# Reordering the hand-over from the projection phase to the scan phase: early load of the first dt/u block, gate transposes before the last projection, and earlier Gelu tiles in the first group

A Trainium2 kernel in raw Bass, reviewed for correctness before it was run.

## The reference

~~~python
import numpy as np
import jax
import jax.numpy as jnp
def _softmax(x, axis=-1):
    return jax.nn.softmax(x, axis=axis)
def _gelu(x):
    return jax.nn.gelu(x, approximate=True)
def _silu(x):
    return jax.nn.silu(x)
def _sigmoid(x):
    return jax.nn.sigmoid(x)
def _layernorm(x, axis=-1, eps=1e-05):
    m = jnp.mean(x, axis=axis, keepdims=True)
    v = jnp.var(x, axis=axis, keepdims=True)
    return (x - m) / jnp.sqrt(v + eps)
def _scatter_add(tgt, idx, src, axis=0):
    return tgt.at[idx].add(src)
def _segment_sum(src, seg, n):
    return jax.ops.segment_sum(src, seg, n)
kernel_name = 'mk_recurrent_d1_jaxref_r8_3d9e85'
def setup_inputs(seed: int=0):
    np.random.seed(seed)
    _w = jnp.asarray
    def _L0_attn_setup():
        import jax, jax.numpy as jnp
        import numpy as np
        from jax import lax
        D_MODEL = 128
        D_STATE = 64
        D_CONV = 4
        EXPAND = 2
        D_INNER = D_MODEL * EXPAND
        BATCH = 2
        T = 128
        EPS = 1e-05
        key = jax.random.key(seed)
        ks = jax.random.split(key, 8)
        s = 0.02
        return {'x': jax.random.normal(ks[0], (BATCH, T, D_MODEL), jnp.float32), 'norm_w': jnp.ones((D_MODEL,), jnp.float32), 'norm_b': jnp.zeros((D_MODEL,), jnp.float32), 'Win': jax.random.normal(ks[1], (D_MODEL, 2 * D_INNER), jnp.float32) * s, 'conv_w': jax.random.normal(ks[2], (D_INNER, 1, D_CONV), jnp.float32) * s, 'conv_b': jnp.zeros((D_INNER,), jnp.float32), 'dt_w': jax.random.normal(ks[3], (D_INNER, D_INNER), jnp.float32) * s, 'dt_b': jnp.zeros((D_INNER,), jnp.float32), 'A_log': jnp.broadcast_to(jnp.log(jnp.arange(1, D_STATE + 1, dtype=jnp.float32))[None, :], (D_INNER, D_STATE)).copy(), 'D': jnp.ones((D_INNER,), jnp.float32), 'Bp': jax.random.normal(ks[4], (D_INNER, D_STATE), jnp.float32) * s, 'Cp': jax.random.normal(ks[5], (D_INNER, D_STATE), jnp.float32) * s, 'Wout': jax.random.normal(ks[6], (D_INNER, D_MODEL), jnp.float32) * s}
    _L0_attn_in = _L0_attn_setup()
    def _L0_ffn_setup():
        import jax, jax.numpy as jnp
        import numpy as np
        B, T, C = (2, 128, 128)
        H = 512
        E_R, E_S, K = (8, 2, 2)
        def _rmsnorm(x, g):
            eps = jnp.finfo(x.dtype).eps
            return x * jax.lax.rsqrt(jnp.mean(x * x, axis=-1, keepdims=True) + eps) * g
        def _experts_mlp(x, g, W1, b1, W2, b2):
            xn = _rmsnorm(x, g)
            h = jnp.einsum('btc,ech->bteh', xn, W1) + b1
            h = jax.nn.gelu(h, approximate=False)
            return jnp.einsum('bteh,ehc->btec', h, W2) + b2
        key = jax.random.key(seed)
        ks = jax.random.split(key, 12)
        s = 0.02
        return {'u': jax.random.normal(ks[0], (B, T, C), dtype=jnp.float32), 'g_shared': jnp.ones((C,), jnp.float32), 'W1_s': jax.random.normal(ks[1], (E_S, C, H), jnp.float32) * s, 'b1_s': jax.random.normal(ks[2], (E_S, H), jnp.float32) * s, 'W2_s': jax.random.normal(ks[3], (E_S, H, C), jnp.float32) * s, 'b2_s': jax.random.normal(ks[4], (E_S, C), jnp.float32) * s, 'g_routed': jnp.ones((C,), jnp.float32), 'W1_r': jax.random.normal(ks[5], (E_R, C, H), jnp.float32) * s, 'b1_r': jax.random.normal(ks[6], (E_R, H), jnp.float32) * s, 'W2_r': jax.random.normal(ks[7], (E_R, H, C), jnp.float32) * s, 'b2_r': jax.random.normal(ks[8], (E_R, C), jnp.float32) * s, 'centroids': jax.random.normal(ks[9], (C, E_R), jnp.float32) * s}
    _L0_ffn_in = _L0_ffn_setup()
    _d = {'L0_attn_x': _L0_attn_in['x'], 'L0_attn_norm_w': _L0_attn_in['norm_w'], 'L0_attn_norm_b': _L0_attn_in['norm_b'], 'L0_attn_Win': _L0_attn_in['Win'], 'L0_attn_conv_w': _L0_attn_in['conv_w'], 'L0_attn_conv_b': _L0_attn_in['conv_b'], 'L0_attn_dt_w': _L0_attn_in['dt_w'], 'L0_attn_dt_b': _L0_attn_in['dt_b'], 'L0_attn_A_log': _L0_attn_in['A_log'], 'L0_attn_D': _L0_attn_in['D'], 'L0_attn_Bp': _L0_attn_in['Bp'], 'L0_attn_Cp': _L0_attn_in['Cp'], 'L0_attn_Wout': _L0_attn_in['Wout'], 'L0_ffn_g_shared': _L0_ffn_in['g_shared'], 'L0_ffn_W1_s': _L0_ffn_in['W1_s'], 'L0_ffn_b1_s': _L0_ffn_in['b1_s'], 'L0_ffn_W2_s': _L0_ffn_in['W2_s'], 'L0_ffn_b2_s': _L0_ffn_in['b2_s'], 'L0_ffn_g_routed': _L0_ffn_in['g_routed'], 'L0_ffn_W1_r': _L0_ffn_in['W1_r'], 'L0_ffn_b1_r': _L0_ffn_in['b1_r'], 'L0_ffn_W2_r': _L0_ffn_in['W2_r'], 'L0_ffn_b2_r': _L0_ffn_in['b2_r'], 'L0_ffn_centroids': _L0_ffn_in['centroids']}
    _x0 = _d['L0_attn_x']
    _d['L0_attn_x'] = jax.random.normal(jax.random.fold_in(jax.random.key(seed), 1), (8, 512, 128), dtype=_x0.dtype)
    del _x0
    return _d
def reference(L0_attn_x, L0_attn_norm_w, L0_attn_norm_b, L0_attn_Win, L0_attn_conv_w, L0_attn_conv_b, L0_attn_dt_w, L0_attn_dt_b, L0_attn_A_log, L0_attn_D, L0_attn_Bp, L0_attn_Cp, L0_attn_Wout, L0_ffn_g_shared, L0_ffn_W1_s, L0_ffn_b1_s, L0_ffn_W2_s, L0_ffn_b2_s, L0_ffn_g_routed, L0_ffn_W1_r, L0_ffn_b1_r, L0_ffn_W2_r, L0_ffn_b2_r, L0_ffn_centroids):
    def _L0_attn_ref(x, norm_w, norm_b, Win, conv_w, conv_b, dt_w, dt_b, A_log, D, Bp, Cp, Wout):
        import jax, jax.numpy as jnp
        import numpy as np
        from jax import lax
        D_MODEL = 128
        D_STATE = 64
        D_CONV = 4
        EXPAND = 2
        D_INNER = D_MODEL * EXPAND
        BATCH = 2
        T = 128
        EPS = 1e-05
        B_sz, T_len, _ = x.shape
        mu = jnp.mean(x, -1, keepdims=True)
        var = jnp.mean(jnp.square(x - mu), -1, keepdims=True)
        h = (x - mu) * lax.rsqrt(var + EPS) * norm_w + norm_b
        xz = h @ Win
        x_ssm, z = jnp.split(xz, 2, axis=-1)
        xc = jnp.pad(x_ssm, ((0, 0), (D_CONV - 1, 0), (0, 0))).transpose(0, 2, 1)
        xconv = lax.conv_general_dilated(xc, conv_w, (1,), 'VALID', dimension_numbers=('NCH', 'OIH', 'NCH'), feature_group_count=D_INNER)
        x_ssm = jax.nn.silu(xconv.transpose(0, 2, 1) + conv_b)
        dt = jax.nn.softplus(x_ssm @ dt_w + dt_b)
        A = -jnp.exp(A_log)
        Bt = x_ssm @ Bp
        Ct = x_ssm @ Cp
        def step(state, inp):
            x_t, dt_t, B_t, C_t = inp
            dA = jnp.exp(dt_t[:, :, None] * A[None])
            state = state * dA + (dt_t * x_t)[:, :, None] * B_t[:, None, :]
            y_t = jnp.einsum('bds,bs->bd', state, C_t)
            return (state, y_t)
        state0 = jnp.zeros((B_sz, D_INNER, D_STATE), x.dtype)
        xs = (x_ssm.transpose(1, 0, 2), dt.transpose(1, 0, 2), Bt.transpose(1, 0, 2), Ct.transpose(1, 0, 2))
        _, ys = lax.scan(step, state0, xs)
        y = ys.transpose(1, 0, 2)
        y = y + x_ssm * D[None, None, :]
        y = y * jax.nn.silu(z)
        return x + y @ Wout
    def _L0_ffn_ref(u, g_shared, W1_s, b1_s, W2_s, b2_s, g_routed, W1_r, b1_r, W2_r, b2_r, centroids):
        import jax, jax.numpy as jnp
        import numpy as np
        B, T, C = (2, 128, 128)
        H = 512
        E_R, E_S, K = (8, 2, 2)
        def _rmsnorm(x, g):
            eps = jnp.finfo(x.dtype).eps
            return x * jax.lax.rsqrt(jnp.mean(x * x, axis=-1, keepdims=True) + eps) * g
        def _experts_mlp(x, g, W1, b1, W2, b2):
            xn = _rmsnorm(x, g)
            h = jnp.einsum('btc,ech->bteh', xn, W1) + b1
            h = jax.nn.gelu(h, approximate=False)
            return jnp.einsum('bteh,ehc->btec', h, W2) + b2
        h_s = _experts_mlp(u, g_shared, W1_s, b1_s, W2_s, b2_s).sum(axis=-2)
        scores = jax.nn.sigmoid(u @ centroids)
        gpk, i_topk = jax.lax.top_k(scores, K)
        gk = gpk / scores.sum(axis=-1, keepdims=True)
        routed_all = _experts_mlp(u, g_routed, W1_r, b1_r, W2_r, b2_r)
        routed_topk = jnp.take_along_axis(routed_all, i_topk[..., None], axis=2)
        h_r = (gk[..., None] * routed_topk).sum(axis=-2)
        return u + h_s + h_r
    x = L0_attn_x
    xn = _layernorm(x, axis=-1)
    s = _L0_attn_ref(xn, L0_attn_norm_w, L0_attn_norm_b, L0_attn_Win, L0_attn_conv_w, L0_attn_conv_b, L0_attn_dt_w, L0_attn_dt_b, L0_attn_A_log, L0_attn_D, L0_attn_Bp, L0_attn_Cp, L0_attn_Wout)
    g = _silu(_L0_ffn_ref(xn, L0_ffn_g_shared, L0_ffn_W1_s, L0_ffn_b1_s, L0_ffn_W2_s, L0_ffn_b2_s, L0_ffn_g_routed, L0_ffn_W1_r, L0_ffn_b1_r, L0_ffn_W2_r, L0_ffn_b2_r, L0_ffn_centroids))
    x = x + s * g
    return x
_drawn_inputs = setup_inputs
def setup_inputs(seed=0):
    import zlib
    import numpy as np
    out = dict(_drawn_inputs(seed))
    spreads = {'L0_attn_norm_w': (1.0, 0.6),
     'L0_attn_norm_b': (0.0, 0.8),
     'L0_attn_conv_b': (0.0, 0.8),
     'L0_attn_dt_b': (0.0, 0.8),
     'L0_attn_D': (1.0, 0.6),
     'L0_ffn_g_shared': (1.0, 0.6),
     'L0_ffn_g_routed': (1.0, 0.6)}
    factors = {'L0_attn_Win': 8.0,
     'L0_attn_conv_w': 8.0,
     'L0_attn_dt_w': 8.0,
     'L0_attn_A_log': 8.0,
     'L0_attn_Bp': 8.0,
     'L0_attn_Cp': 8.0,
     'L0_attn_Wout': 8.0,
     'L0_ffn_b1_s': 8.0,
     'L0_ffn_b2_s': 5.171,
     'L0_ffn_W1_r': 8.0,
     'L0_ffn_b1_r': 8.0,
     'L0_ffn_W2_r': 8.0,
     'L0_ffn_b2_r': 8.0,
     'L0_ffn_centroids': 8.0}
    for name, (base, spread) in spreads.items():
        noise = np.random.default_rng([zlib.crc32(name.encode()), seed]).standard_normal(out[name].shape)
        drawn = base * np.exp(spread * noise) if base else spread * noise
        out[name] = jnp.asarray(drawn.astype(out[name].dtype))
    for name, factor in factors.items():
        out[name] = (out[name] * factor).astype(out[name].dtype)
    return out
~~~

## The kernel before

This version passed the check below.

Parts that the change does not touch are left out, as marked.

~~~python
from contextlib import ExitStack
import concourse.bass as bass
from concourse import mybir
F32 = mybir.dt.float32
BF16 = mybir.dt.bfloat16
ALU = mybir.AluOpType
ACT = mybir.ActivationFunctionType
X_AXIS = mybir.AxisListType.X
ds = bass.ds
P = 128
F32_EPS = 1.1920928955078125e-07
LN_EPS = 1e-5
def mamba_gated_moe(nc, x, norm_w, norm_b, Win, conv_w, conv_b, dt_w, dt_b, A_log, Dskip, Bp, Cp, Wout,
                    g_shared, W1_s, b1_s, W2_s, b2_s, g_routed, W1_r, b1_r, W2_r, b2_r, centroids, out):
    NB, L, C = x.shape
    T = NB * L
    NT = T // P
    TPB = L // P
    DI, S = A_log.shape
    NH = DI // P
    K = conv_w.shape[2]
    E, _, H = W1_r.shape
    ES = W1_s.shape[0]
    HT = H // P
    SG = S // E
    assert ES * HT == E and S % E == 0 and NH == 2
    SQ = S // 2
    TAPE = 2 * SG
    HP = P // 2
    CG = SG // 2
    ctx = ExitStack()
    with ctx:
        def sb(name, shape, dt=F32):
            return ctx.enter_context(nc.sbuf_tensor(name, shape, dt))
        def sem(name):
            return ctx.enter_context(nc.semaphore(name))
        def dram(name, shape):
            return nc.dram_tensor(name, shape, F32, kind="Internal").ap()
# ... lines 39 to 61 left out
        NW, NBI, GS, GR = (vecs[:, i:i + 1] for i in range(4))
        CBI = [vecs[:, 4 + h:5 + h] for h in range(NH)]
        DTB = [vecs[:, 6 + h:7 + h] for h in range(NH)]
        DSK = [vecs[:, 8 + h:9 + h] for h in range(NH)]
# ... lines 66 to 73 left out
        TF = T
# ... lines 75 to 77 left out
        X, XN, SQX, HN = tok[0], tok[1], tok[2], tok[3]
        XNT, HTT = reg[0], reg[4]
        cur = [TF]
        def take(size, shape=None, **kw):
            a = arena[:, cur[0]:cur[0] + size]
            cur[0] += size
            return a.rearrange(shape, **kw) if shape else a
        XP = take(NH * (L + K - 1), "p (h t) -> p h t", h=NH)
        CV = take(NH * L, "p (h t) -> p h t", h=NH)
        XS = take(NH * L, "p (h t) -> p h t", h=NH)
        SZ = take(NH * L, "p (h t) -> p h t", h=NH)
        V = take(NH * L, "p (h t) -> p h t", h=NH)
        EX = take(NH * L, "p (h t) -> p h t", h=NH)
        LW = take(NH * L, "p (h t) -> p h t", h=NH)
        WM = take(NH * L, "p (h t) -> p h t", h=NH)
        DT = take(NH * L, "p (h t) -> p h t", h=NH)
        U = take(NH * L, "p (h t) -> p h t", h=NH)
        RB = take(L)[0:S, :]
        BH = take(3 * L // 2).bitcast(BF16).rearrange("p (k t) -> p k t", k=3)[0:S]
        CS = take(L)[0:S, :]
# ... lines 98 to 101 left out
        PAIRS = (P, NT, E, E)
        same, larger = (reg[5][:, k * NT * E * E:(k + 1) * NT * E * E].rearrange("p (j a b) -> p j a b", a=E, b=E)
                        for k in range(2))
        GT = reg[5][0:E, :]
        cur[0] = 0
        dA = take(TAPE * L, "p (n t) -> p n t", t=L)
        CB = take(2 * CG * L, "p (q s t) -> p q s t", q=2, s=CG)
# ... lines 109 to 129 left out
        ps = [ctx.enter_context(nc.psum_tensor(f"ps{i}", [P, L], F32)) for i in range(8)]
# ... lines 131 to 139 left out
        def _(sp):
# ... lines 141 to 147 left out
            n = 0
            for dst, src in (
                    (win_sb[:], Win), (dtw_sb[:], dt_w.rearrange("(h p) n -> p h n", p=P)),
                    (bp_sb[:], Bp.rearrange("(h p) n -> p h n", p=P)),
# ... lines 152 to 165 left out
                with nc.allow_non_contiguous_dma(reason="small per-channel vectors"):
                    sp.dma_start(dst, src).then_inc(s["w"], 16)
                n += 1
            for e in range(ES):
# ... lines 170 to 176 left out
            sp.dma_start(xn_d, XNT).then_inc(s["xnout"], 16)
            snap = lambda v: v if isinstance(v, int) else sp.snap(v)
            def store_z(b):
                t0 = snap(b * L)
                sp.wait_ge(s["xpz"], b + 2)
                sp.dma_start(sz_d[:, :, ds(t0, L)].rearrange("h p t -> p h t"), SZ).then_inc(s["sxz"], 16)
            def store_x(b):
                t0 = snap(b * L)
                sp.wait_ge(s["xs"], b * NH + 2 * NH)
                sp.dma_start(xs_d[:, :, ds(t0, L)].rearrange("h p t -> p h t"), XS).then_inc(s["sxz"], 16)
            def store_dt(b):
                t0 = snap(b * L)
                sp.wait_ge(s["cc"], b + 2)
                sp.dma_start(c_d[:, ds(t0, L)], CS).then_inc(s["sdt"], 16)
                sp.wait_ge(s["bh"], b + 2)
                for k in range(3):
                    for q in range(2):
                        sp.dma_start(b_parts[k * SQ:(k + 1) * SQ, q, ds(t0, L)],
                                     BH[q * SQ:(q + 1) * SQ, k, :]).then_inc(s["sdt"], 16)
                sp.wait_ge(s["dtu"], b + 2)
                sp.dma_start(dt_d[:, :, ds(t0, L)].rearrange("h p t -> p h t"), DT).then_inc(s["sdt"], 16)
                sp.dma_start(u_d[:, :, ds(t0, L)].rearrange("h p t -> p h t"), U).then_inc(s["sdt"], 16)
            store_z(0)
            store_x(0)
            with sp.Fori(1, NB) as b:
                store_dt(b - 1)
                store_z(b)
                store_x(b)
            store_dt(NB - 1)
            sp.wait_ge(s["sxz"], 16 * N_SXZ * (NB + 1))
            sp.wait_ge(s["sdt"], 16 * N_SDT * (NB + 1))
            sp.wait_ge(s["xnout"], 16)
            sp.wait_ge(s["w"], 16 * N_W)
            for dst, src in ((dtb, dt_d), (ub, u_d)):
                sp.dma_start(dst[:, 0, :, :], src[:, :, 0:L].rearrange("h p t -> p h t")).then_inc(s["dtl"], 16)
            def load_group(b, g, first=False):
                for half in range(2):
                    srow = snap(g * SG + half * CG)
                    tb = snap(b * L)
                    sp.wait_ge(s["prod"], (b * S + g * SG) + (half * CG + CG))
                    sp.dma_start(CB[:, half, :, :],
                                 c_d[ds(srow, CG), ds(tb, L)].unsqueeze(0).broadcast_to((P, CG, L))
                                 ).then_inc(s[f"c{half}"], 16)
                    if half == 0:
                        sp.wait_ge(s["w1u"], b * E + g + 1)
                        sp.dma_start(w1b[:, 0:HT, :].rearrange("p n k -> p (n k)"),
                                     W1_r[ds(g, 1)].rearrange("e c h -> (e c) h")).then_inc(s["w1l"], 16)
                        sp.dma_start(w1b[:, HT, :], w1sh_d[ds(g, 1)].rearrange("e c h -> (e c) h")
                                     ).then_inc(s["w1l"], 16)
                    else:
                        sp.wait_ge(s["w2u"], b * E + g + 1)
                        sp.dma_start(w2b[:, 0:HT, :],
                                     W2_r[ds(g, 1)].rearrange("e (t h) c -> (e h) t c", h=P)).then_inc(s["w2l"], 16)
                        sp.dma_start(w2b[:, HT, :], w2sh_d[ds(g, 1)].rearrange("e h c -> (e h) c")
                                     ).then_inc(s["w2l"], 16)
                        if first:
                            sp.wait_ge(s["gtc"], NB)
                            sp.dma_start(gate_d, GT).then_inc(s["scr"], 16)
                            sp.wait_ge(s["scr"], 16)
                        sp.wait_ge(s["fg"], b * E + g + 1)
                        sp.dma_start(gateb, gate_d[ds(g, 1), ds(tb, L)].broadcast_to((P, L))
                                     ).then_inc(s["gl"], 16)
            def store_result(b):
                row = snap(b + 0)
                sp.wait_ge(s["res"], b + 2)
                sp.dma_start(out[ds(row, 1)].rearrange("b (j p) c -> p (b j) c", p=P), res
                             ).then_inc(s["store"], 16)
            def load_block(b, first):
                load_group(b, 0, first)
                nb = snap(((b + 1) % NB) * L)
                slot = snap(((b + 1) % 2) * (NH * L))
                sp.wait_ge(s["scan"], b * (2 * S) + TAPE)
                sp.wait_ge(s["dtl"], b * 32 + 32)
                for dst, src in ((dtb, dt_d), (ub, u_d)):
                    flat = dst.rearrange("p n h t -> p (n h t)")
                    sp.dma_start(flat[:, ds(slot, NH * L)].rearrange("p (h t) -> p h t", h=NH),
                                 src[:, :, ds(nb, L)].rearrange("h p t -> p h t")).then_inc(s["dtl"], 16)
                tb = snap(b * L)
                if not first:
                    sp.wait_ge(s["ss"], b + 0)
                sp.dma_start(xnb, xn_d[:, ds(tb, L)]).then_inc(s["xl"], 16)
                if not first:
                    store_result(b - 1)
                with sp.Fori(1, E) as g:
                    load_group(b, g)
                row = snap(b + 0)
                sp.wait_ge(s["res"], b + 1)
                for dst, src in ((xsb, xs_d), (szb, sz_d)):
                    for h in range(NH):
                        sp.dma_start(dst[HP * h:HP * h + HP, :, :],
                                     src[h, :, ds(tb, L)].rearrange("(r q) t -> q r t", q=HP)).then_inc(s["fin"], 16)
                sp.dma_start(gtb, gate_d[:, ds(tb, L)]).then_inc(s["fin"], 16)
                sp.dma_start(xb, x[ds(row, 1)].rearrange("b (j p) c -> p (b j) c", p=P)).then_inc(s["fin"], 16)
# ... lines 270 to 273 left out
            sp.wait_ge(s["store"], 16 * NB + 16)
            sp.wait_ge(s["dtl"], 32 * (NB + 1))
        @block.gpsimd
        def _(pool):
            m = s["mask"]
            nc.gpsimd.memset(ident[:], 0.0).then_inc(m, 1)
            nc.gpsimd.memset(pick[:], 0.0).then_inc(m, 1)
            nc.gpsimd.memset(tri[:], 1.0).then_inc(m, 1)
# ... lines 282 to 303 left out
            link(tt(same[:, :, :, 0:2], larger[:, :, :, 0:2], larger[:, :, :, 2:4], ALU.add))
            tt(rank[:], same[:, :, :, 0], same[:, :, :, 1], ALU.add).then_inc(s["rank"], 1)
            link(tt(larger[:, :, 0, 0:4], sc[:, :, 0:4], sc[:, :, 4:8], ALU.add))
            link(tt(larger[:, :, 1, 0:2], larger[:, :, 0, 0:2], larger[:, :, 0, 2:4], ALU.add))
            tt(st[:, 0, :], larger[:, :, 1, 0], larger[:, :, 1, 1], ALU.add).then_inc(s["rank"], 1)
            pool.drain().then_inc(s["prod"], 2 * CG)
            pool.sem_inc(s["fgu"], 1)
            def group(b, g, head=False):
                for i in range(SG):
                    n = b * S + g * SG
# ... lines 314 to 335 left out
        def _(act):
# ... lines 337 to 357 left out
            for b in range(NB):
                act.wait_ge(s["trx"], b + 1)
                nc.scalar.copy(XNT[:, b * L:(b + 1) * L], ps[b][:]).then_inc(s["evx"], 1)
            for b in range(NB):
                act.wait_ge(s["trh"], 2 * b + 1)
                nc.scalar.activation(HTT[:, b * L:(b + 1) * L], ps[2 * b % 8][:], ACT.Identity,
                                     scale=NW, bias=NBI).then_inc(s["evh"], 1)
            base = chain[0]
            NL = 2
            for name, free in (("xs", NH), ("pad", NH), ("xpz", 1), ("ln", 1), ("cc", 1)):
                act.sem_inc(s[name], free)
            def pad(b):
                act.wait_ge(s["win"], b * 4 + 2)
                act.wait_ge(s["conv"], b * NH + NH)
                for h in range(NH):
                    nc.scalar.copy(XP[:, h, K - 1:K - 1 + L], ps[h][:]).then_inc(s["pad"], 1)
            def silu_z(b):
                act.wait_ge(s["win"], b * 4 + 4)
                act.wait_ge(s["sxz"], b * (16 * N_SXZ) + 16 * N_SXZ)
                for h in range(NH):
                    ins = nc.scalar.activation(SZ[:, h, :], ps[NH + h][:], ACT.Silu)
                ins.then_inc(s["xpz"], 1)
            def silu_x(b):
# ... lines 381 to 384 left out
            def softplus_parts(b):
                def lnk(ins, k):
                    ins.then_inc(s["ach"], 1)
                    act.wait_ge(s["ach"], b * NL + (base + k))
                act.wait_ge(s["dtp"], b + 1)
                act.wait_ge(s["dtu"], b + 1)
                nc.scalar.activation(V[:, 0, :], ps[4][:], ACT.Identity, bias=DTB[0])
                lnk(nc.scalar.activation(V[:, 1, :], ps[5][:], ACT.Identity, bias=DTB[1]), 1)
                lnk(nc.scalar.activation(EX, V, ACT.Abs), 2)
                nc.scalar.activation(EX, EX, ACT.Exp, scale=-1.0).then_inc(s["vexp"], 1)
                act.wait_ge(s["vexp"], b + 1)
                nc.scalar.activation(LW, EX, ACT.Ln, bias=1.0).then_inc(s["ln"], 1)
                act.wait_ge(s["cpp"], b + 1)
                act.wait_ge(s["sdt"], b * (16 * N_SDT) + 16 * N_SDT)
                nc.scalar.copy(CS, ps[7][0:S, :]).then_inc(s["cc"], 1)
            pad(0)
            silu_z(0)
            silu_x(0)
            act.wait_ge(s["score"], 1)
            nc.scalar.activation(sc[:].rearrange("p j e -> p (j e)"), ps[4][:, 0:NT * E], ACT.Sigmoid).then_inc(s["sig"], 1)
            with act.Fori(1, NB) as b:
                pad(b)
                softplus_parts(b - 1)
                silu_z(b)
                silu_x(b)
            softplus_parts(NB - 1)
            for b in range(NB):
                act.wait_ge(s["gtr"], b + 1)
                nc.scalar.copy(GT[:, b * L:(b + 1) * L], ps[b % 4][0:E, :]).then_inc(s["gtc"], 1)
            act.sem_inc(s["gelu"], 1)
            act.wait_ge(s["sxz"], 16 * N_SXZ * (NB + 1))
            act.wait_ge(s["sdt"], 16 * N_SDT * (NB + 1))
            act.wait_ge(s["dtu"], NB + 1)
            dflat = dtb.rearrange("p n h t -> p (n h t)")
            aflat = nA[:].rearrange("p h s -> p (h s)")
            snap = lambda v: v if isinstance(v, int) else act.snap(v)
            def group(b, g, slot, last=None):
                u = b * E + g
                m0 = (b * E + g) * TAPE
                for i in range(SG):
                    for h in range(NH):
                        act.wait_ge(s["scan"], m0 + (2 * i + h + 1))
                        act.sem_inc(s["held"], 1)
                        col = snap(g * SG + (h * S + i))
                        nc.scalar.activation(dA[:, 2 * i + h, :], dflat[:, ds(slot + h * L, L)], ACT.Exp,
                                             scale=aflat[:, ds(col, 1)]).then_inc(s["da"], 1)
                if last is None and isinstance(b, int) and isinstance(g, int):
                    act.wait_ge(s["scr"], 16)
                act.wait_ge(s["w2u"], u + 1)
                for t in range(HT + 1):
                    bias = b1r_sb[:, ds(g * HT + t, 1)] if t < HT else b1s_sb[:, ds(g, 1)]
                    act.wait_ge(s["fh"], u * (HT + 1) + (t + 1))
                    act.wait_ge(s["w"], 16 * N_W)
                    nc.scalar.activation(hid[:, t, :], fh[t % 2][:], ACT.Gelu, bias=bias).then_inc(s["gelu"], 1)
                if last is not None:
                    silu_of(last)
            def silu_of(b):
                act.wait_ge(s["fs"], b + 2)
                nc.scalar.activation(gated, fS, ACT.Silu).then_inc(s["silu"], 1)
            def run(b, last):
                slot = b if isinstance(b, int) else act.snap((b % 2) * (NH * L))
                act.wait_ge(s["dtl"], b * 32 + 32)
                group(b, 0, slot, last)
                with act.Fori(1, E) as g:
                    group(b, g, slot)
            run(0, None)
            with act.Fori(1, NB) as b:
                run(b, b - 1)
            silu_of(NB - 1)
        @block.vector
        def _(dve):
            chain = [0]
            def link(ins):
                chain[0] += 1
                ins.then_inc(s["vch"], 1)
                dve.wait_ge(s["vch"], chain[0])
            V_ = nc.vector
            half = [slice(k * NT // 2, (k + 1) * NT // 2) for k in range(2)]
            for k, j in enumerate(half):
                dve.wait_ge(s[f"x{k}"], 16)
                link(V_.reduce_sum(st[:, 0, j], X[:, j, :], X_AXIS))
                link(V_.tensor_scalar(st[:, 0, j], st[:, 0, j], 1.0 / C, None, ALU.mult))
                V_.tensor_tensor(XN[:, j, :], X[:, j, :], bc3(st[:, 0, j], C), ALU.subtract).then_inc(s["xc"], 1)
            for k, j in enumerate(half):
                dve.wait_ge(s["sq"], k + 1)
                link(V_.reduce_sum(st[:, 1, j], SQX[:, j, :], X_AXIS))
                V_.tensor_scalar(st[:, 1, j], st[:, 1, j], 1.0 / C, LN_EPS, ALU.mult, ALU.add).then_inc(s["var"], 1)
# ... lines 472 to 475 left out
            for k, j in enumerate(half):
                dve.wait_ge(s["xn"], k + 1)
                link(V_.reduce_sum(st[:, 3, j], XN[:, j, :], X_AXIS))
                link(V_.tensor_scalar(st[:, 3, j], st[:, 3, j], 1.0 / C, None, ALU.mult))
                V_.tensor_tensor(HN[:, j, :], XN[:, j, :], bc3(st[:, 3, j], C), ALU.subtract).then_inc(s["hc"], 1)
            for k, j in enumerate(half):
                dve.wait_ge(s["sq"], k + 3)
                link(V_.reduce_sum(st[:, 4, j], SQX[:, j, :], X_AXIS))
                link(V_.tensor_scalar(st[:, 4, j], st[:, 4, j], 1.0 / C, None, ALU.mult))
                link(V_.tensor_tensor(st[:, 5, j], st[:, 3, j], st[:, 3, j], ALU.mult))
                link(V_.scalar_tensor_tensor(st[:, 5, j], st[:, 5, j], F32_EPS, st[:, 4, j], ALU.add, ALU.add))
                V_.tensor_scalar(st[:, 4, j], st[:, 4, j], LN_EPS, None, ALU.add).then_inc(s["var"], 1)
            for k, j in enumerate(half):
                dve.wait_ge(s["sd"], k + 3)
# ... lines 490 to 493 left out
            for b in range(NB):
                dve.wait_ge(s["trh"], 2 * b + 2)
                for dst, g in ((x_rr, GR), (x_rs, GS)):
                    ins = V_.tensor_scalar(dst[:, b * L:(b + 1) * L], ps[(2 * b + 1) % 8][:], g, None, ALU.mult)
                ins.then_inc(s["evr"], 1)
            dve.wait_ge(s["mask"], N_MASK)
            for h in range(NH):
                V_.tensor_scalar(diagD[:, h, :], ident[:], DSK[h], None, ALU.mult).then_inc(s["evr"], 1)
            link(V_.memset(XP[:, :, 0:K - 1], 0.0))
            dve.sem_inc(s["conv"], NH)
# ... lines 504 to 506 left out
            NCONV, NSOFT = NH * (K - 1), 6
            def convolve(b, done):
                k = 0
                dve.wait_ge(s["pad"], b * NH + 2 * NH)
                for h in range(NH):
                    dve.wait_ge(s["xs"], b * NH + (h + 1))
                    ins = V_.tensor_scalar(CV[:, h, :], XP[:, h, 0:L], convw_sb[:, h, 0:1], None, ALU.mult)
                    for j in range(1, K):
                        k += 1
                        ins.then_inc(s["vch"], 1)
                        dve.wait_ge(s["vch"], done + k)
                        ins = V_.scalar_tensor_tensor(CV[:, h, :], XP[:, h, j:j + L], convw_sb[:, h, j:j + 1],
                                                      CV[:, h, :], ALU.mult, ALU.add)
                    ins.then_inc(s["conv"], 1)
            def parts_and_dt(b, done):
                k = [0]
                def lnk(ins):
                    k[0] += 1
                    ins.then_inc(s["vch"], 1)
                    dve.wait_ge(s["vch"], done + k[0])
                dve.wait_ge(s["bpp"], b + 1)
                dve.wait_ge(s["sdt"], b * (16 * N_SDT) + 16 * N_SDT)
                lnk(V_.tensor_copy(BH[:, 0, :], ps[6][0:S, :]))
                V_.tensor_tensor(RB, ps[6][0:S, :], BH[:, 0, :], ALU.subtract).then_inc(s["bmv"], 1)
                dve.wait_ge(s["bmv"], b * 2 + 1)
                lnk(V_.tensor_copy(BH[:, 1, :], RB))
                V_.tensor_tensor(RB, RB, BH[:, 1, :], ALU.subtract).then_inc(s["bmv"], 1)
                dve.wait_ge(s["bmv"], b * 2 + 2)
                V_.tensor_copy(BH[:, 2, :], RB).then_inc(s["bh"], 1)
                dve.wait_ge(s["vexp"], b + 1)
                lnk(V_.tensor_scalar(WM, EX, 1.0, -1.0, ALU.add, ALU.add))
                lnk(V_.tensor_tensor(WM, EX, WM, ALU.subtract))
                dve.wait_ge(s["ln"], b + 2)
                lnk(V_.tensor_tensor(WM, WM, LW, ALU.add))
                lnk(V_.scalar_tensor_tensor(flat(DT), flat(V), 0.0, flat(WM), ALU.max, ALU.add))
                V_.tensor_tensor(U, DT, XS, ALU.mult).then_inc(s["dtu"], 1)
                assert k[0] == NSOFT, k[0]
            base, NL = chain[0], NCONV + NSOFT
            convolve(0, base)
            dve.wait_ge(s["sig"], 1)
            other = sc[:].unsqueeze(2).broadcast_to(PAIRS)
            own = sc[:].unsqueeze(3).broadcast_to(PAIRS)
            V_.tensor_tensor(same, other, own, ALU.is_equal).then_inc(s["cmp"], 1)
            V_.tensor_tensor(larger, other, own, ALU.is_gt).then_inc(s["cmp"], 1)
            with dve.Fori(1, NB) as b:
                convolve(b, b * NL + (base + NCONV - NL))
                parts_and_dt(b - 1, b * NL + (base + 2 * NCONV - NL))
            parts_and_dt(NB - 1, base + NCONV + (NB - 1) * NL)
            done = base + NB * NL
            dve.wait_ge(s["rank"], 2)
            V_.scalar_tensor_tensor(rank[:].rearrange("p j e -> p (j e)"), rank[:].rearrange("p j e -> p (j e)"),
                                    1.5, sc[:].rearrange("p j e -> p (j e)"), ALU.is_lt, ALU.mult).then_inc(s["vch"], 1)
            V_.reciprocal(st[:, 0, :], st[:, 0, :]).then_inc(s["vch"], 1)
            dve.wait_ge(s["vch"], done + 2)
            V_.tensor_tensor(rank[:], rank[:], bc3(st[:, 0, :], E), ALU.mult).then_inc(s["gate"], 1)
            dve.wait_ge(s["sxz"], 16 * N_SXZ * (NB + 1))
            dve.wait_ge(s["sdt"], 16 * N_SDT * (NB + 1))
            dve.sem_inc(s["scan"], TAPE)
            dve.sem_inc(s["mul"], NH)
            dve.sem_inc(s["fg"], 1)
            dve.sem_inc(s["res"], 1)
            dve.sem_inc(s["fs"], 1)
            uflat = ub.rearrange("p n h t -> p (n h t)")
            def gate_y(b):
                dve.wait_ge(s["fin"], b * (16 * N_FIN) + 16 * N_FIN)
                dve.wait_ge(s["acc"], b + 1)
                for r in range(2):
                    V_.tensor_tensor(yg[:, r, :], acc[r][:], szb[:, r, :], ALU.mult).then_inc(s["yg"], 1)
                dve.wait_ge(s["tot"], b + 1)
                dve.wait_ge(s["fgu"], b * E + (E + 1))
                V_.tensor_tensor(fS, ft[:], fsum, ALU.add).then_inc(s["fs"], 1)
            def residual(b):
                dve.wait_ge(s["wo"], b + 1)
                V_.tensor_tensor(sS, ft[:], xnb, ALU.add).then_inc(s["ss"], 1)
            def gate_s(b):
                dve.wait_ge(s["ss"], b + 1)
                dve.wait_ge(s["silu"], b + 1)
                V_.tensor_tensor(gated, gated, sS, ALU.mult).then_inc(s["gated"], 1)
            def result(b):
                dve.wait_ge(s["trf"], b + 1)
                dve.wait_ge(s["store"], b * 16 + 16)
                V_.tensor_tensor(res, ft[:].rearrange("p (j c) -> p j c", c=C), xb, ALU.add).then_inc(s["res"], 1)
            def group(b, g, slot, last=None):
                m0 = (b * E + g) * TAPE
                n0 = (b * E + g) * SG
                for i in range(SG):
                    if i == 0:
                        dve.wait_ge(s["dtl"], b * 32 + 32)
                    dve.wait_ge(s["bbc"], n0 + (i + 1))
                    for h in range(NH):
                        m = 2 * i + h
                        dve.wait_ge(s["scan"], m0 + (m + TAPE - 1))
                        V_.tensor_tensor(dBx[h][:], uflat[:, ds(slot + h * L, L)], Bbc[:],
                                         ALU.mult).then_inc(s["mul"], 1)
                    dve.wait_ge(s["prod"], n0 + (i + 1 + 2 * CG - 2))
                    for h in range(NH):
# ... lines 603 to 605 left out
                        V_.tensor_tensor_scan(hs[:, i % 2, h, :], dA[:, m, :], dBx[h][:], 0.0,
                                              ALU.mult, ALU.add).then_inc(s["scan"], 1)
                    if last is not None:
                        {1: gate_y, 2: residual, 3: gate_s, 5: result}.get(i, lambda b: None)(last)
                    if i == SG - 2:
                        dve.wait_ge(s["gl"], b * (16 * E) + g * 16 + 16)
                        dve.wait_ge(s["fgu"], b * E + g + 1)
                        dve.wait_ge(s["fo"], b * E + g + 1)
                        V_.tensor_tensor(fgate, fo[:], gateb, ALU.mult).then_inc(s["fg"], 1)
            def run(b, last):
                slot = b if isinstance(b, int) else dve.snap((b % 2) * (NH * L))
                group(b, 0, slot, last)
                with dve.Fori(1, E) as g:
                    group(b, g, slot)
# ... lines 620 to 622 left out
            for step in (gate_y, residual, gate_s, result):
                step(NB - 1)
        @block.tensor
        def _(pe):
            mm = nc.tensor.matmul
            pe.wait_ge(s["mask"], N_MASK)
            pe.wait_ge(s["w"], 16 * N_W)
            snap = lambda v: v if isinstance(v, int) else pe.snap(v)
            def turn(bank, src, b):
                for j in range(TPB):
                    ins = nc.tensor.transpose(bank[:, j * P:(j + 1) * P], src[:, b * TPB + j, :], ident[:])
                return ins
            for b in range(NB):
                pe.wait_ge(s["xn"], 1 + b // (NB // 2))
                turn(ps[b], XN, b).then_inc(s["trx"], 1)
            for b in range(NB):
                if b < 4:
# ... lines 640 to 643 left out
                pe.wait_ge(s["hn"], 1 + b // (NB // 2))
                turn(ps[2 * b % 8], HN, b).then_inc(s["trh"], 1)
                pe.wait_ge(s["rn"], 1 + b // (NB // 2))
                turn(ps[(2 * b + 1) % 8], SQX, b).then_inc(s["trh"], 1)
            pe.wait_ge(s["evh"], NB)
            pe.wait_ge(s["evr"], NB)
            def project_in(b):
# ... lines 651 to 653 left out
                for j in range(2 * NH):
                    mm(ps[j][:], win_sb[:, j * P:(j + 1) * P], HTT[:, ds(t0, L)], start=True, stop=True
                       ).then_inc(s["win"], 1)
            def project_dt_b_c(b):
                pe.wait_ge(s["ln"], b + 1)
                pe.wait_ge(s["bh"], b + 1)
                pe.wait_ge(s["cc"], b + 1)
                pe.wait_ge(s["xs"], b * NH + 2 * NH)
                for o in range(NH):
                    for h in range(NH):
                        ins = mm(ps[4 + o][:], dtw_sb[:, h, o * P:(o + 1) * P], XS[:, h, :],
                                 start=(h == 0), stop=(h == NH - 1))
                ins.then_inc(s["dtp"], 1)
                for bank, w, done in ((6, bp_sb, "bpp"), (7, cp_sb, "cpp")):
                    for h in range(NH):
                        ins = mm(ps[bank][0:S, :], w[:, h, :], XS[:, h, :], start=(h == 0), stop=(h == NH - 1))
                    ins.then_inc(s[done], 1)
            project_in(0)
            for j in range(NT):
                ins = mm(ps[4][:, j * E:(j + 1) * E], XNT[:, j * P:(j + 1) * P], cent_sb[:], start=True, stop=True)
            ins.then_inc(s["score"], 1)
            pe.wait_ge(s["sig"], 1)
            with pe.Fori(1, NB) as b:
                project_in(b)
                project_dt_b_c(b - 1)
            project_dt_b_c(NB - 1)
            pe.wait_ge(s["gate"], 1)
            pe.wait_ge(s["pad"], NB * NH + NH)
            pe.wait_ge(s["xpz"], NB + 1)
            for b in range(NB):
                if b >= 4:
                    pe.wait_ge(s["gtc"], b - 3)
                for j in range(TPB):
                    ins = nc.tensor.transpose(ps[b % 4][0:E, j * P:(j + 1) * P], rank[:, b * TPB + j, :], ident[:])
                ins.then_inc(s["gtr"], 1)
            pe.wait_ge(s["sxz"], 16 * N_SXZ * (NB + 1))
            pe.wait_ge(s["sdt"], 16 * N_SDT * (NB + 1))
            pe.wait_ge(s["gtc"], NB)
            pe.wait_ge(s["ln"], NB + 1)
            pe.wait_ge(s["cc"], NB + 1)
            bflat = b_parts[:].rearrange("p q t -> p (q t)")
            pflat = pick[:].rearrange("p s m -> p (s m)")
            pe.sem_inc(s["ysum"], 2)
            pe.sem_inc(s["w1u"], 1)
            pe.sem_inc(s["w2u"], 1)
            def open_sum(bank, stop=False):
                mm(bank[:], zrow[:, 0:P], zrow[:], start=True, stop=stop)
            def bcast(n0, i, col, sel):
                pe.wait_ge(s["mul"], n0 * 2 + (2 * i + NH))
                mm(Bbc[:], pflat[:, ds(sel, P)], bflat[:, ds(col, L)], start=True, stop=True).then_inc(s["bbc"], 1)
            def ysum(n0, i):
                pe.wait_ge(s["prod"], n0 + (i + 1 + 2 * CG))
                pe.sem_inc(s["taken"], 1)
                for r, h in ((0, 0), (1, 1), (0, 1), (1, 0)):
                    q = slice(HP * r, HP * r + HP)
                    ins = mm(acc[r][HP * h:HP * h + HP, :], ident[q, q], pr[q, i % 2, h, :], start=False, stop=False,
                             skip_group_check=True)
                ins.then_inc(s["ysum"], 1)
            def close_sums(b):
                pe.wait_ge(s["fin"], b * (16 * N_FIN) + 16 * N_FIN)
                for r in range(2):
                    ins = mm(acc[r][:], diagD[:, r, :], xsb[:, r, :], start=False, stop=True)
                ins.then_inc(s["acc"], 1)
                mm(ft[:], b2r_sb[:], gtb, start=False, stop=False)
                mm(ft[:], b2s_sb[:], ones_s[:], start=False, stop=True).then_inc(s["tot"], 1)
            def project_out(b):
                pe.wait_ge(s["fs"], b + 2)
# ... lines 721 to 724 left out
            def turn_back(b):
                pe.wait_ge(s["gated"], b + 1)
                for j in range(TPB):
                    ins = nc.tensor.transpose(ft[:, j * P:(j + 1) * P], gated[:, j * P:(j + 1) * P], ident[:])
                ins.then_inc(s["trf"], 1)
            W1_AT = {0: (0, 1), 1: (2, 3), 2: (4,)}
            W2_AT = {4: (0, 1), 5: (2, 3), 6: (4,)}
            def group(b, g, t0, last=None, head=False):
                n0 = (b * E + g) * SG
                u = b * E + g
                for i in range(SG):
                    sidx = g * SG + i
                    bcast(n0, i, snap((sidx // SQ) * T + t0), snap((sidx % SQ) * P))
                    if not head or i >= 2 or last is not None:
                        if head and i == 2:
                            if last is not None:
                                pe.wait_ge(s["yg"], last * 2 + 2)
                            for r in range(2):
                                open_sum(acc[r])
# ... lines 744 to 750 left out
                    if head and i == SG - 2:
                        if last is not None:
                            pe.wait_ge(s["res"], last + 2)
                        open_sum(ft)
                    for t in W1_AT.get(i, ()):
# ... lines 756 to 760 left out
                        src = x_rr if t < HT else x_rs
                        mm(fh[t % 2][:], w1b[:, t, :], src[:, ds(t0, L)], start=True, stop=True).then_inc(s["fh"], 1)
                    if i == 3:
                        pe.wait_ge(s["fh"], (u + 1) * (HT + 1))
                        pe.sem_inc(s["w1u"], 1)
                    for t in W2_AT.get(i, ()):
# ... lines 767 to 773 left out
                        else:
                            pe.wait_ge(s["gelu"], u * (HT + 1) + HT + 2)
                            mm(ft[:], w2b[:, t, :], hid[:, t, :], start=False, stop=False).then_inc(s["w2u"], 1)
            def run(b, last):
                t0 = snap(b * L)
                group(b, 0, t0, last, head=True)
# ... lines 780 to 789 left out
N_W = 21 + 4
ARENA = 32512
N_MASK = 10
N_SXZ = 2
N_SDT = 1 + 6 + 2
N_FIN = 6
_INS = ['L0_attn_x', 'L0_attn_norm_w', 'L0_attn_norm_b', 'L0_attn_Win', 'L0_attn_conv_w', 'L0_attn_conv_b',
# ... lines 797 to 799 left out
def kernel(**inputs):
# ... lines 801 to 806 left out
    for name in _INS:
        a = _np.ascontiguousarray(inputs[name])
        arrays[f"in_{name}_dram"] = a
        args.append(nc.dram_tensor(f"in_{name}_dram", a.shape, _mybir.dt.from_np(a.dtype), kind="ExternalInput").ap())
    shape = inputs['L0_attn_x'].shape
    args.append(nc.dram_tensor("out_0_dram", shape, _mybir.dt.float32, kind="ExternalOutput").ap())
# ... lines 813 to 816 left out
~~~

## The change

The change shortens the gap between the per-block projection phase and the scan. The sync queue loads block 0 of dt and u as soon as `HTT` is no longer read and block 0's stores have landed. The routing gates and half of their transposes run ahead of the last block's softplus work. In the very first group ScalarE computes the expert's hidden tiles after two scan steps instead of after all sixteen exponentials, so TensorE is fed sooner.

~~~diff
--- before.py
+++ after.py
@@ -201,15 +201,17 @@
             with sp.Fori(1, NB) as b:
                 store_dt(b - 1)
                 store_z(b)
                 store_x(b)
+            sp.wait_ge(s["win"], 4 * NB)
+            sp.wait_ge(s["sdt"], 16 * N_SDT * 2)
+            for dst, src in ((dtb, dt_d), (ub, u_d)):
+                sp.dma_start(dst[:, 0, :, :], src[:, :, 0:L].rearrange("h p t -> p h t")).then_inc(s["dtl"], 16)
             store_dt(NB - 1)
             sp.wait_ge(s["sxz"], 16 * N_SXZ * (NB + 1))
             sp.wait_ge(s["sdt"], 16 * N_SDT * (NB + 1))
             sp.wait_ge(s["xnout"], 16)
             sp.wait_ge(s["w"], 16 * N_W)
-            for dst, src in ((dtb, dt_d), (ub, u_d)):
-                sp.dma_start(dst[:, 0, :, :], src[:, :, 0:L].rearrange("h p t -> p h t")).then_inc(s["dtl"], 16)
             def load_group(b, g, first=False):
                 for half in range(2):
                     srow = snap(g * SG + half * CG)
                     tb = snap(b * L)
@@ -406,46 +408,52 @@
                 pad(b)
                 softplus_parts(b - 1)
                 silu_z(b)
                 silu_x(b)
+            def copy_gates(blocks):
+                for b in blocks:
+                    act.wait_ge(s["gtr"], b + 1)
+                    nc.scalar.copy(GT[:, b * L:(b + 1) * L], ps[b % 4][0:E, :]).then_inc(s["gtc"], 1)
+            copy_gates(range(4))
             softplus_parts(NB - 1)
-            for b in range(NB):
-                act.wait_ge(s["gtr"], b + 1)
-                nc.scalar.copy(GT[:, b * L:(b + 1) * L], ps[b % 4][0:E, :]).then_inc(s["gtc"], 1)
+            copy_gates(range(4, NB))
             act.sem_inc(s["gelu"], 1)
             act.wait_ge(s["sxz"], 16 * N_SXZ * (NB + 1))
             act.wait_ge(s["sdt"], 16 * N_SDT * (NB + 1))
             act.wait_ge(s["dtu"], NB + 1)
             dflat = dtb.rearrange("p n h t -> p (n h t)")
             aflat = nA[:].rearrange("p h s -> p (h s)")
             snap = lambda v: v if isinstance(v, int) else act.snap(v)
-            def group(b, g, slot, last=None):
+            def group(b, g, slot, last=None, first=False):
                 u = b * E + g
                 m0 = (b * E + g) * TAPE
                 for i in range(SG):
+                    if first and i == 2:
+                        hidden_tiles(b, g, u)
                     for h in range(NH):
                         act.wait_ge(s["scan"], m0 + (2 * i + h + 1))
                         act.sem_inc(s["held"], 1)
                         col = snap(g * SG + (h * S + i))
                         nc.scalar.activation(dA[:, 2 * i + h, :], dflat[:, ds(slot + h * L, L)], ACT.Exp,
                                              scale=aflat[:, ds(col, 1)]).then_inc(s["da"], 1)
-                if last is None and isinstance(b, int) and isinstance(g, int):
-                    act.wait_ge(s["scr"], 16)
+                if not first:
+                    hidden_tiles(b, g, u)
+                if last is not None:
+                    silu_of(last)
+            def hidden_tiles(b, g, u):
                 act.wait_ge(s["w2u"], u + 1)
                 for t in range(HT + 1):
                     bias = b1r_sb[:, ds(g * HT + t, 1)] if t < HT else b1s_sb[:, ds(g, 1)]
                     act.wait_ge(s["fh"], u * (HT + 1) + (t + 1))
                     act.wait_ge(s["w"], 16 * N_W)
                     nc.scalar.activation(hid[:, t, :], fh[t % 2][:], ACT.Gelu, bias=bias).then_inc(s["gelu"], 1)
-                if last is not None:
-                    silu_of(last)
             def silu_of(b):
                 act.wait_ge(s["fs"], b + 2)
                 nc.scalar.activation(gated, fS, ACT.Silu).then_inc(s["silu"], 1)
             def run(b, last):
                 slot = b if isinstance(b, int) else act.snap((b % 2) * (NH * L))
                 act.wait_ge(s["dtl"], b * 32 + 32)
-                group(b, 0, slot, last)
+                group(b, 0, slot, last, first=last is None)
                 with act.Fori(1, E) as g:
                     group(b, g, slot)
             run(0, None)
             with act.Fori(1, NB) as b:
@@ -550,16 +558,16 @@
             V_.tensor_tensor(larger, other, own, ALU.is_gt).then_inc(s["cmp"], 1)
             with dve.Fori(1, NB) as b:
                 convolve(b, b * NL + (base + NCONV - NL))
                 parts_and_dt(b - 1, b * NL + (base + 2 * NCONV - NL))
-            parts_and_dt(NB - 1, base + NCONV + (NB - 1) * NL)
-            done = base + NB * NL
+            done = base + NCONV + (NB - 1) * NL
             dve.wait_ge(s["rank"], 2)
             V_.scalar_tensor_tensor(rank[:].rearrange("p j e -> p (j e)"), rank[:].rearrange("p j e -> p (j e)"),
                                     1.5, sc[:].rearrange("p j e -> p (j e)"), ALU.is_lt, ALU.mult).then_inc(s["vch"], 1)
             V_.reciprocal(st[:, 0, :], st[:, 0, :]).then_inc(s["vch"], 1)
             dve.wait_ge(s["vch"], done + 2)
             V_.tensor_tensor(rank[:], rank[:], bc3(st[:, 0, :], E), ALU.mult).then_inc(s["gate"], 1)
+            parts_and_dt(NB - 1, done + 2)
             dve.wait_ge(s["sxz"], 16 * N_SXZ * (NB + 1))
             dve.wait_ge(s["sdt"], 16 * N_SDT * (NB + 1))
             dve.sem_inc(s["scan"], TAPE)
             dve.sem_inc(s["mul"], NH)
@@ -675,18 +683,21 @@
             pe.wait_ge(s["sig"], 1)
             with pe.Fori(1, NB) as b:
                 project_in(b)
                 project_dt_b_c(b - 1)
-            project_dt_b_c(NB - 1)
+            def turn_gates(blocks):
+                for b in blocks:
+                    if b >= 4:
+                        pe.wait_ge(s["gtc"], b - 3)
+                    for j in range(TPB):
+                        ins = nc.tensor.transpose(ps[b % 4][0:E, j * P:(j + 1) * P], rank[:, b * TPB + j, :], ident[:])
+                    ins.then_inc(s["gtr"], 1)
             pe.wait_ge(s["gate"], 1)
             pe.wait_ge(s["pad"], NB * NH + NH)
             pe.wait_ge(s["xpz"], NB + 1)
-            for b in range(NB):
-                if b >= 4:
-                    pe.wait_ge(s["gtc"], b - 3)
-                for j in range(TPB):
-                    ins = nc.tensor.transpose(ps[b % 4][0:E, j * P:(j + 1) * P], rank[:, b * TPB + j, :], ident[:])
-                ins.then_inc(s["gtr"], 1)
+            turn_gates(range(4))
+            project_dt_b_c(NB - 1)
+            turn_gates(range(4, NB))
             pe.wait_ge(s["sxz"], 16 * N_SXZ * (NB + 1))
             pe.wait_ge(s["sdt"], 16 * N_SDT * (NB + 1))
             pe.wait_ge(s["gtc"], NB)
             pe.wait_ge(s["ln"], NB + 1)
~~~

## The check

The check is the build for the chip, then a run in the instruction-level simulator with its race detector on. The run must end, and the outputs must be finite and agree with the reference within bounds. The ways it can end:

A. it passes
B. a data race: two accesses to the same memory (SBUF, PSUM or DRAM) that nothing orders, a PSUM bank conflict among them
C. a semaphore race: a wait that different increments can meet, or an increment or clear that is not ordered with a wait and can change what the wait sees
D. deadlock or hang: instructions wait on each other for ever, whether the build finds the cycle, the simulator stops, or the run times out
E. NaN or inf turns up in an output or on the way
F. wrong values: finite, but they differ from the reference by more than the check allows
G. a read of memory that was never written or still holds another tile's data, or an access out of bounds
H. the build refuses the kernel: no space, an operand or instruction that the hardware rules do not allow, or a check of the builder such as low-precision accumulation
I. the chip stops the program with an error

## The review, before the run

Sizes used: NB=8, L=512, T=4096, S=64, E=8, SG=8, TAPE=16, CG=4.

**Vector chain.** Before the loop's end `vch` has risen by NCONV + 7·NL, which is the new `done`. Two increments follow, then `wait_ge(vch, done + 2)`, and `parts_and_dt(NB - 1, done + 2)` continues from there. The counts agree.

**Gate transposes.** `turn_gates(range(4))` writes ps[0..3] after `pad` ≥ 18 and `xpz` ≥ 9, so ScalarE has emptied those banks. Blocks 4 to 7 wait for `gtc` 1 to 4. `copy_gates(range(4))` supplies these before `softplus_parts(NB - 1)`. `project_dt_b_c(7)` uses only ps[4..7] and waits `ln`, `bh`, `cc` ≥ 8. No cycle is found: of the softplus work, VectorE's gate needs only that through block 6.

**Early dt/u load, DRAM side.** `sdt` starts with a free 144, so 288 means `store_dt(0)` is complete. `store_dt(1)` cannot start before ScalarE has seen 288, so no later store can fill that count. The total of `dtl` is unchanged.

**Early dt/u load, SBUF side.** The wait `win` ≥ 32 frees `HTT` (reg[4]). That suits `dtb` and `ub` only if they lie inside it. Their `take` lines are not shown. The work buffers run from column 4096 to 16134, with DT and U at about 12294 to 14342 and still live for block 7.

**Order lost with the move.** Previously both `dtl` loads were issued after `sp.wait_ge(s["xnout"], 16)`. ScalarE's `act.wait_ge(s["dtl"], b * 32 + 32)` therefore also meant that the store `sp.dma_start(xn_d, XNT)` had finished reading. Now the loads are issued ahead of that wait.

`XNT = reg[0]` evidently occupies columns 0 to 4095, because the work buffers start at TF = 4096. `dA` is taken at `cur[0] = 0` and covers 0 to 8191. The first exponentials write `dA[:, 0..3, :]`, columns 0 to 2047.

ScalarE's remaining waits are `sxz`, `sdt`, `dtu`, `dtl` and `scan`. VectorE's free `scan` count follows only `sxz` and `sdt`. None of these carries `xnout`. The store is long finished in time, but nothing shown orders it with the write. The Trainium skill's page "DMA: Bandwidth & Descriptors" denies that sharing a queue gives general DMA ordering. It does grant that earlier reads finish within one engine's queue, so a lenient race model could accept this.

**Second order removed.** The first group used to hold `act.wait_ge(s["scr"], 16)` before writing `hid`. `scr` signals that `gate_d <- GT` has been read out. Such a special wait makes sense if `hid` shares columns with `GT` (reg[5], 20480 to 24575).

The wait is gone and `hidden_tiles` runs earlier. Its waits are `w2u`, `fh` and `w`. `fh` follows the w1 loads, which the sync queue issues before the `GT` store. If the two overlap, nothing orders them. The placement of `hid` is not shown.

**Liveness of the early Gelus.** Four exponentials precede them. TensorE reaches W1 tiles 0 and 1 at i=0, tiles 2 and 3 at i=1, and tile 4 at i=2.
- `bcast` at i=2 needs `mul` ≥ 6. VectorE's step i=1 supplies it from the scans of step 0.
- Of the scans, the first product needs only that of step 0. It does not appear to need a later exponential, though part of the pool code is unseen.

So no deadlock is found.

**Numerics, shapes, build.** The instructions are the same ones in another order, with no new operand forms. `GT` and the gates still pass through `gtc` ≥ 8 before `gate_d` is stored. Values should agree if the ordering holds.

**Least trust.** The reuse of the `XNT` columns by `dA` once `dtl` no longer stands behind `xnout`; next, `hid` without `scr`. Both are write-after-read conflicts with a store's source.

A 27%, B 62%, C 4%, D 3%, E 0.5%, F 1%, G 1.5%, H 0.5%, I 0.5%

Forecast: B.

## The result

The version failed with a data race.

~~~text
RaceCondition: Single-core race (core 0)
WRITE(arena) without proper synchronization with prior op READ(arena) that updates s_scr to 16, but this WRITE only waited on s_scr >= 0. The prior op is SDMA packets on HWDGE queue of SP (qSPDynamicHW) engines 0,1,2,3,4,5,6,7 (#123 on engine 0).
Prior Instruction I-194 :  SP DMACopy wait:S[s_gtc]>=8 out=[dt.float32@gate_scratch_set:[[4096, 8], [1, 4096]]] in=[dt.float32@arena_set+20480:[[32512, 8], [1, 4096]]] queue=qSPDynamicHW mode=Copy oob_is_err=True cce_op=AluOpType.bypass single_packet=False ant_dge_precooked=True  update:S[s_scr]+=16
Current Instruction I-818 : ACT Activation wait:S[s_w]>=400 out=[dt.float32@arena_set+20480:[[32512, 128], [1, 512]]] in=[dt.float32@ps5_set:[[512, 128], [1, 512]], dt.float32@b1r_sb_set:[[32, 128], [1, 1]], 1, 0] func=ActivationFunctionType.Gelu  update:S[s_gelu]++1
~~~

## The repair

A later version passed the same check. Against the failing version:

~~~diff
--- before.py
+++ after.py
@@ -201,18 +201,20 @@
             with sp.Fori(1, NB) as b:
                 store_dt(b - 1)
                 store_z(b)
                 store_x(b)
             sp.wait_ge(s["win"], 4 * NB)
             sp.wait_ge(s["sdt"], 16 * N_SDT * 2)
             for dst, src in ((dtb, dt_d), (ub, u_d)):
                 sp.dma_start(dst[:, 0, :, :], src[:, :, 0:L].rearrange("h p t -> p h t")).then_inc(s["dtl"], 16)
             store_dt(NB - 1)
+            sp.wait_ge(s["gtc"], NB)
+            sp.dma_start(gate_d, GT).then_inc(s["scr"], 16)
             sp.wait_ge(s["sxz"], 16 * N_SXZ * (NB + 1))
             sp.wait_ge(s["sdt"], 16 * N_SDT * (NB + 1))
             sp.wait_ge(s["xnout"], 16)
             sp.wait_ge(s["w"], 16 * N_W)
             def load_group(b, g, first=False):
                 for half in range(2):
                     srow = snap(g * SG + half * CG)
                     tb = snap(b * L)
                     sp.wait_ge(s["prod"], (b * S + g * SG) + (half * CG + CG))
@@ -226,20 +228,18 @@
                         sp.dma_start(w1b[:, HT, :], w1sh_d[ds(g, 1)].rearrange("e c h -> (e c) h")
                                      ).then_inc(s["w1l"], 16)
                     else:
                         sp.wait_ge(s["w2u"], b * E + g + 1)
                         sp.dma_start(w2b[:, 0:HT, :],
                                      W2_r[ds(g, 1)].rearrange("e (t h) c -> (e h) t c", h=P)).then_inc(s["w2l"], 16)
                         sp.dma_start(w2b[:, HT, :], w2sh_d[ds(g, 1)].rearrange("e h c -> (e h) c")
                                      ).then_inc(s["w2l"], 16)
                         if first:
-                            sp.wait_ge(s["gtc"], NB)
-                            sp.dma_start(gate_d, GT).then_inc(s["scr"], 16)
                             sp.wait_ge(s["scr"], 16)
                         sp.wait_ge(s["fg"], b * E + g + 1)
                         sp.dma_start(gateb, gate_d[ds(g, 1), ds(tb, L)].broadcast_to((P, L))
                                      ).then_inc(s["gl"], 16)
             def store_result(b):
                 row = snap(b + 0)
                 sp.wait_ge(s["res"], b + 2)
                 sp.dma_start(out[ds(row, 1)].rearrange("b (j p) c -> p (b j) c", p=P), res
                              ).then_inc(s["store"], 16)
@@ -422,18 +422,19 @@
             act.wait_ge(s["dtu"], NB + 1)
             dflat = dtb.rearrange("p n h t -> p (n h t)")
             aflat = nA[:].rearrange("p h s -> p (h s)")
             snap = lambda v: v if isinstance(v, int) else act.snap(v)
             def group(b, g, slot, last=None, first=False):
                 u = b * E + g
                 m0 = (b * E + g) * TAPE
                 for i in range(SG):
                     if first and i == 2:
+                        act.wait_ge(s["scr"], 16)
                         hidden_tiles(b, g, u)
                     for h in range(NH):
                         act.wait_ge(s["scan"], m0 + (2 * i + h + 1))
                         act.sem_inc(s["held"], 1)
                         col = snap(g * SG + (h * S + i))
                         nc.scalar.activation(dA[:, 2 * i + h, :], dflat[:, ds(slot + h * L, L)], ACT.Exp,
                                              scale=aflat[:, ds(col, 1)]).then_inc(s["da"], 1)
                 if not first:
                     hidden_tiles(b, g, u)
~~~

## Which parts matter

Each of these was run through the same check:

- only the part of the repair at lines 210 to 210 (from `sp.wait_ge(s["sxz"], 16 * N_SXZ * (NB + 1))`) of the failing version: failed with a data race ("RaceCondition: Single-core race (core 0) / WRITE(gate_scratch) without proper synchronization with prior op WRITE(gate_scratch) that updates s_scr to 16, but this WRITE only waited on s_scr >= 0. Both are SDMA packets (numbered per (queue, engine) ring, over the whole run, in the order their producers registered them): prior is packets on HWDGE queue of SP (qSPDynamicHW) engines 0,1,2,3,4,5,6,7 (#117 on engine 0); current is packets on HWDGE queue of SP (qSPDynamicHW) engines 0,1,2,3,4,5,6,7 (#124 on engine 0): same ring (engine 0), but no packet from #1")
- only the part of the repair at lines 235 to 236 (from `sp.wait_ge(s["gtc"], NB)`) of the failing version: deadlocked ("DeadlockException: Deadlock detected! / simulate(): machine quiescent with 5 timeline(s) still parked — deadlock: /   core 0 I-1029: parked on SemWait { wait: SyncWait { sync_type: semaphore, id: 147, ant_name: Some("s_scan"), wait_mode: sem_ge_reg, wait_value: None, wait_reg: Some("Activation_tmp_1026") }, receive_overhead_ns: 4 }")
- only the part of the repair at lines 431 to 431 (from `hidden_tiles(b, g, u)`) of the failing version: passed the check

## Why

**The fault.** The change deleted the one wait that held ScalarE back from the gate store's source.

The old `group` had `act.wait_ge(s["scr"], 16)` between the last exponential of the first group and the Gelu tiles. In the new code `hidden_tiles(b, g, u)` runs at `i == 2`, and no wait on `scr` remains on that engine.

**The overlap.** The tool message gives both addresses.
- The prior instruction is `sp.dma_start(gate_d, GT).then_inc(s["scr"], 16)`. It reads 8 partitions by 4096 columns from arena column 20480. That is `GT = reg[5][0:E, :]`, since 5 × 4096 = 20480.
- The current instruction is a Gelu that writes 128 partitions by 512 columns at the same column 20480. Its bias has 32 columns and is read with no offset, so it is column 0: t = 0 and g = 0. The first such Gelu to run is in the static first group, b = 0.

That Gelu output therefore covers the gates of block 0 for all eight experts.

**The order of events.** Before this Gelu ScalarE waits for `w2u` ≥ 1, `fh` ≥ 1 and `w` ≥ 400 (16 × 25).
- TensorE supplies `w2u` ≥ 1 for free with `pe.sem_inc(s["w2u"], 1)`.
- `w` covers the early constant loads.
- `fh` ≥ 1 is TensorE's first product, which needs the w1 weights.

In `load_group(0, 0, first=True)` the sync queue issues the w1 loads in half 0. It issues the `GT` store only in half 1, after the w2 loads. Everything ScalarE waits for can hold before the store has read its source. Hence "this WRITE only waited on s_scr >= 0".

Waiting for `gtc` ≥ 8 on the sync queue orders ScalarE's gate copies before the store. It does not order the store before the later overwrite.

**What the repair does.** The line `act.wait_ge(s["scr"], 16)` before `hidden_tiles` removes the fault. Applied alone to the failing version it passed. It is a real ordering: the full 16 means the store has completed, so its source has been read. Later Gelus follow it on the same engine.

It makes no cycle. Past the waits of the projection phase, the sync queue reaches the store through free counts (`prod` 8, `w1u` 1, `w2u` 1) and `gtc` 8, which ScalarE raises before the scan.

**The other two parts** only move the store earlier.
- Adding the early store alone leaves two stores into `gate_d`, and the check reported a write against a write on `gate_scratch`.
- Removing the late store alone leaves `sp.wait_ge(s["scr"], 16)` with no increment, so the sync queue parks there for ever. `gateb` is then never loaded. VectorE comes after the scans of i = 6 to `dve.wait_ge(s["gl"], ...)` and stops with `scan` at 16 + 14 = 30. ScalarE, in its group loop at g = 1, needs 16 + 15 = 31 for the first exponential of i = 7. This fits the printed wait on `s_scan`; the other four parked timelines are not printed.

The move plausibly lets `scr` arrive sooner, so that the early Gelus wait less. No run shown measures that, and it is not needed for correctness.

**Not settled.** Whether the store was still reading when the Gelu wrote is not stated. Whether the gate values would have come out wrong is also not shown, because the checker stopped the run.

## On a chip

It could do harm on a chip: if the Gelu lands before the store has read those columns, `gate_d` receives hidden activations in place of gates and the routed sum is wrong without an error. This rests on the code's waits and addresses and on the Trainium skill's "DMA: Bandwidth & Descriptors", under which only the full completion count tells that a transfer has landed. Whether the real timing would lose this race is not shown.

## The review in hindsight

The letter was right, and the review named the true cause, but only second. The deciding step was "`fh` follows the w1 loads, which the sync queue issues before the `GT` store". Together with the deleted `scr` wait and the other two waits listed there, `w2u` and `w`, it shows that no wait of the early Gelu tiles covers the store. It rightly left the placement of `hid` open, as that is not printed.

The real flaw is the ranking: the "reuse of the `XNT` columns by `dA`" was put first, on the ground that "None of these carries `xnout`". The repaired version keeps the early `dtl` load, and so does the version with only the `scr` wait restored; both passed.

The review itself cited the rule that earlier reads finish within one engine's queue and allowed that a lenient race model could accept the case, but did not follow the rule through ScalarE's waits. The `XNT` store only reads `XNT`. ScalarE waits for the full `sxz` and `sdt` counts of stores issued later on the same queue, and the 128-partition ones among them should use the same sixteen engines. For `GT` no such later transfer is waited on. Whether the checker accepted the `XNT` case for that reason is not shown.

## What to carry to other kernels

When a change deletes or moves a wait, find what that semaphore's producer reads as well as what it writes: a store's completion also releases its source buffer for reuse. Then list the remaining waits ahead of each later compute instruction that writes that buffer and, where the store is on the sync queue as here, check that one of them can be met only after the store has completed. A wait fed by loads issued before the store proves nothing about it. When consumer work is pulled earlier, carry its guard along; here the restored wait alone passed the check.
